# A change to a kernel

A Trainium2 kernel in Tile for eight cores. Each change is traced through the code before it is run; then its result is given, and at the end why.

## The inputs

From the reference program:

~~~python
kernel_name = 'mk_adaln_d1_jaxref_r8_807a4a'
~~~

The reference program's inputs, by name, type and shape, before any split over the cores:

~~~text
L0_attn_x: bfloat16 [16, 256, 128]
L0_attn_W_Q: bfloat16 [128, 128]
L0_attn_W_K: bfloat16 [128, 128]
L0_attn_W_V: bfloat16 [128, 128]
L0_attn_W_O: bfloat16 [128, 128]
L0_ffn_ln_w: bfloat16 [128]
L0_ffn_Wg: bfloat16 [128, 8]
L0_ffn_bg: bfloat16 [8]
L0_ffn_W1a: bfloat16 [8, 128, 512]
L0_ffn_b1a: bfloat16 [8, 512]
L0_ffn_W1b: bfloat16 [8, 128, 512]
L0_ffn_b1b: bfloat16 [8, 512]
L0_ffn_W2: bfloat16 [8, 512, 128]
L0_ffn_b2: bfloat16 [8, 128]
L0_c: bfloat16 [16, 128]
L0_wmod: bfloat16 [128, 768]
~~~

## The kernel

This version passes the check below.

~~~python
from contextlib import ExitStack
import numpy as np
import ml_dtypes
import concourse.bass as bass
import concourse.tile as tile
from concourse import mybir
F32, BF, F16 = mybir.dt.float32, mybir.dt.bfloat16, mybir.dt.float16
A = mybir.AluOpType
AX = mybir.AxisListType
AF = mybir.ActivationFunctionType
def input_shard_spec():
    eight = ("core_a", "core_b", "hbm")
    return {"L0_attn_x": (eight, None, None), "L0_c": (eight, None)}
def _tables():
    theta = 1.0 / 10000.0 ** (np.arange(0, 8, 2, dtype=np.float32) / 8)
    ang = np.outer(np.arange(256, dtype=np.float32), theta)
    ang = np.concatenate([ang, ang], -1)
    cos, sin = np.cos(ang).T, np.sin(ang).T
    tq = np.concatenate([cos, sin, cos, sin], 0)
    tk = np.concatenate([cos, cos, sin, sin], 0)
    return np.stack([np.tile(tq, (4, 1)), np.tile(tk, (4, 1))], 1).astype(np.float16)
def _selections():
    ident = np.eye(128, dtype=np.float32)
    flip = np.zeros((8, 8), np.float32)
    for i in range(4):
        flip[i + 4, i] = -1.0
        flip[i, i + 4] = 1.0
    plain = np.eye(8, dtype=np.float32)
    sel = np.zeros((2, 128, 512), np.float32)
    for h in range(16):
        g, j = divmod(h, 4)
        c0 = g * 128 + j * 32
        for side, parts in enumerate(((plain, flip, plain, flip), (plain, plain, flip, flip))):
            for k, part in enumerate(parts):
                sel[side, 8 * h : 8 * h + 8, c0 + 8 * k : c0 + 8 * k + 8] = part
    return np.concatenate([ident, sel[0], sel[1]], 1).astype(ml_dtypes.bfloat16)
def _masks():
    big = -1e30
    k = np.arange(32)[:, None, None]
    j = np.arange(4)[None, :, None]
    n = np.arange(128)[None, None, :]
    a1 = np.where(32 * j + k > n, big, 0.0)
    rep = np.tile(np.eye(32)[:, None, :], (1, 4, 1))
    oh = np.zeros((32, 4, 128))
    for g in range(4):
        oh[g, g, :] = -1.0
    one = np.concatenate([m.reshape(32, -1) for m in (a1[:, 0:1], rep, oh, a1[:, 1:])], 1)
    a2 = np.where(n > 32 * j + k, big, 0.0).reshape(32, -1)
    tiled = np.tile(one, (4, 1))
    return np.concatenate([tiled[:, 0:768], np.tile(a2, (4, 1)), tiled[:, 768:]], 1).astype(ml_dtypes.bfloat16)
def kernel(tc: tile.TileContext, ins: dict, outs: list) -> None:
    nc = tc.nc
    x_in, out = ins["L0_attn_x"], outs[0]
    V, S, G, T = nc.vector, nc.scalar, nc.gpsimd, nc.tensor
    SCALE = float(1.0 / np.sqrt(8.0))
    SPLIT = 4
    tab_d = nc.inline_tensor(_tables(), name="rope_tables")
    sel_d = nc.inline_tensor(_selections(), name="selections")
    msk_d = nc.inline_tensor(_masks(), name="masks")
    with tc.sbuf_pool(name="const", bufs=1) as C, tc.sbuf_pool(name="work", bufs=2) as W, tc.psum_pool(
        name="ps", bufs=2
    ) as PS, ExitStack() as order:
        EN = mybir.EngineType
        order.enter_context(tc.manual_schedule(engines={EN.PE, EN.DVE, EN.Activation}))
        early = ExitStack()
        PR = early.enter_context(tc.psum_pool(name="pr", bufs=3))
        def ring(name="r"):
            return PR.tile([128, 2, 512], F32, tag="r", bufs=3, name=name)
        experts = {}
        def bank(name, dt=F32):
            return experts["pool"].tile([128, 512 if dt == F32 else 1024], dt, tag="c", bufs=6, name=name)
        def extra(dt=F32, name="m"):
            return bank(name, dt) if experts else small(dt, name)
        def small(dt=F32, name="m"):
            return PS.tile([128, 512 if dt == F32 else 1024], dt, tag="m", bufs=2, name=name)
        x = C.tile([128, 2, 2, 128], BF, name="x")
        nc.sync.dma_start(out=x[:], in_=x_in.rearrange("b (p i) d -> p b i d", i=2))
        cT = C.tile([128, 2], BF, name="cT")
        S.dma_start(out=cT[:], in_=ins["L0_c"].rearrange("b d -> d b"))
        S.preload_act_table_set("exp_and_others")
        sel = C.tile([128, 1152], BF, name="sel")
        wqkvo = C.tile([128, 4, 128], BF, name="wqkvo")
        wmod = C.tile([128, 768], BF, name="wmod")
        tab = C.tile([128, 2, 256], F16, name="tab")
        msk = C.tile([128, 1664], BF, name="msk")
        nc.sync.dma_start(out=wmod[:, 0:256], in_=ins["L0_wmod"][:, 0:256])
        nc.sync.dma_start(out=sel[:], in_=sel_d[:, :])
        nc.sync.dma_start(out=wqkvo[:, 0, :], in_=ins["L0_attn_W_Q"][:, :])
        nc.sync.dma_start(out=wqkvo[:, 1, :], in_=ins["L0_attn_W_K"][:, :])
        nc.sync.dma_start(out=tab[:], in_=tab_d[:, :, :])
        nc.sync.dma_start(out=wqkvo[:, 2, :], in_=ins["L0_attn_W_V"][:, :])
        nc.sync.dma_start(out=wqkvo[:, 3, :], in_=ins["L0_attn_W_O"][:, :])
        nc.sync.dma_start(out=msk[:, 0:1408], in_=msk_d[:, 0:1408])
        nc.sync.dma_start(out=wmod[:, 256:768], in_=ins["L0_wmod"][:, 256:768])
        rep = msk[:, 128:256].rearrange("p (g n) -> p g n", g=4)
        oh = msk[:, 256:768].rearrange("p (g n) -> p g n", g=4)
        a2 = msk[:, 768:1280].rearrange("p (j n) -> p j n", j=4)
        a1 = [msk[:, 0:128]] + [msk[:, 1280 + 128 * k : 1408 + 128 * k] for k in range(3)]
        lnw = C.tile([128, 1], BF, name="lnw")
        nc.sync.dma_start(out=lnw[:], in_=ins["L0_ffn_ln_w"].rearrange("(d one) -> d one", one=1))
        wg = C.tile([128, 8], BF, name="wg")
        nc.sync.dma_start(out=wg[:], in_=ins["L0_ffn_Wg"][:, :])
        bg = C.tile([128, 8], BF, name="bg")
        nc.sync.dma_start(out=bg[:], in_=ins["L0_ffn_bg"][:].partition_broadcast(128))
        w1a = [C.tile([128, 512], BF, name=f"w1a{e}") for e in range(8)]
        w1b = [C.tile([128, 512], BF, name=f"w1b{e}") for e in range(8)]
        w2 = [C.tile([128, 4, 128], BF, name=f"w2{e}") for e in range(8)]
        b1a = C.tile([128, 8, 4], BF, name="b1a")
        b1b = C.tile([128, 8, 4], BF, name="b1b")
        b2 = C.tile([8, 128], BF, name="b2")
        nc.sync.dma_start(out=b1a[:], in_=ins["L0_ffn_b1a"].rearrange("e (p c) -> p e c", c=4))
        nc.sync.dma_start(out=b1b[:], in_=ins["L0_ffn_b1b"].rearrange("e (p c) -> p e c", c=4))
        nc.sync.dma_start(out=b2[:], in_=ins["L0_ffn_b2"][:, :])
        for e in range(8):
            nc.sync.dma_start(out=w1a[e][:], in_=ins["L0_ffn_W1a"][e])
            nc.sync.dma_start(out=w1b[e][:], in_=ins["L0_ffn_W1b"][e])
            nc.sync.dma_start(out=w2[e][:], in_=ins["L0_ffn_W2"][e].rearrange("(p c) d -> p c d", c=4))
        nc.sync.dma_start(out=msk[:, 1408:1664], in_=msk_d[:, 1408:1664])
        wz = C.tile([128, 512], BF, name="wz")
        V.memset(wz[:], 0.0)
        pwz = small(name="pwz")
        def warm(p, n):
            for _ in range(n):
                T.matmul(p[:, 0:512], wz[:, 0:128], wz[:], start=True, stop=True, skip_group_check=True)
        warm(pwz, 8)
        ident = sel[:, 0:128]
        id16 = C.tile([128, 128], F16, name="id16")
        zero = C.tile([128, 1], F32, name="zero")
        one16 = C.tile([128, 1], F16, name="one16")
        V.memset(one16[:], 1.0)
        va = [C.tile([128, 2, 16, 9], F16, name=f"va{b}") for b in range(2)]
        mz = [[C.tile([128, 256], BF, name=f"mz{b}{h}") for h in range(2)] for b in range(2)]
        for b in range(2):
            for h in range(2):
                G.memset(mz[b][h][:], 0.0)
            G.memset(va[b][:], 1.0)
        st = C.tile([128, 2, 2, 6], F32, name="st")
        mv = C.tile([128, 2, 2, 2], F32, name="mv")
        z = [C.tile([128, 2, 128], F16, name=f"z{b}") for b in range(2)]
        mhalf = C.tile([128, 2], F32, name="mhalf")
        biast = C.tile([128, 1], F32, name="biast")
        BIAS = float(72.0 / SCALE)
        V.memset(biast[:], BIAS)
        V.memset(mhalf[:], -0.5)
        def rsqrt(dst, src, eps):
            V.tensor_scalar_add(dst, src, float(eps))
            G.tensor_tensor(dst, dst, mhalf[:], A.pow)
        def ln1(b):
            rs = C.tile([128, 2], F32, name=f"rs{b}")
            for i in range(2):
                V.bn_stats(st[:, b, i, :], x[:, b, i, :])
            yield
            for i in range(2):
                V.bn_aggr(mv[:, b, i, :], st[:, b, i, :])
            yield
            rsqrt(rs[:], mv[:, b, :, 1], 1e-5)
            yield
            for i in range(2):
                V.tensor_scalar(z[b][:, i, :], x[:, b, i, :], mv[:, b, i, 0:1], rs[:, i : i + 1], A.subtract, A.mult)
                yield
        n0, n1 = ln1(0), ln1(1)
        cs = C.tile([128, 2], F32, name="cs")
        sc = C.tile([128, 2], F16, name="sc")
        scb = C.tile([128, 2, 128], F16, name="scb")
        mT = C.tile([128, 4], F32, name="modT")
        S.activation(cs[:], cT[:], AF.Exp, scale=-1.0)
        next(n0)
        next(n0)
        V.tensor_scalar_add(cs[:], cs[:], 1.0)
        next(n0)
        V.reciprocal(cs[:], cs[:])
        next(n1)
        V.tensor_mul(sc[:], cs[:], cT[:])
        G.tensor_copy(scb[:], sc[:].unsqueeze(2).to_broadcast([128, 2, 128]))
        next(n1)
        V.tensor_copy(id16[:], ident)
        next(n1)
        pm = small(name="pm")
        for k in range(2):
            T.matmul(pm[:, 2 * k : 2 * k + 2], wmod[:, k * 128 : (k + 1) * 128], sc[:], start=k == 0, stop=k == 1, skip_group_check=True)
        next(n0)
        next(n0)
        V.tensor_copy(mT[:, 0:2], pm[:, 0:2])
        V.tensor_scalar_add(mT[:, 2:4], pm[:, 2:4], 1.0)
        warm(pwz, 1)
        next(n1)
        wqk = C.tile([128, 2, 512], BF, name="wqk")
        wv = C.tile([128, 128], BF, name="wv")
        woT = C.tile([128, 128], F32, name="woT")
        def weights():
            p = ring("pw")
            for i in range(2):
                T.matmul(p[:, i, :], wqkvo[:, i, :], sel[:, 128 + 512 * i : 640 + 512 * i], start=True, stop=True)
            S.copy(wqk[:, 0, :], p[:, 0, :])
            S.copy(wqk[:, 1, :], p[:, 1, :])
            pvo = small(name="pvo")
            T.matmul(pvo[:, 0:128], wqkvo[:, 2, :], ident, start=True, stop=False, skip_group_check=True)
            T.matmul(pvo[:, 128:256], wqkvo[:, 3, :], ident, start=False, stop=True, skip_group_check=True)
            S.copy(wv[:], pvo[:, 0:128])
            S.copy(woT[:], pvo[:, 128:256])
        h1 = [C.tile([128, 256], F16, name=f"h1{b}") for b in range(2)]
        qt = [C.tile([128, 4, 256], F16, name=f"qt{b}") for b in range(2)]
        kt = [C.tile([128, 4, 256], F16, name=f"kt{b}") for b in range(2)]
        def h1_of(b):
            pz = small(F16, "pz")
            for i in range(2):
                T.transpose(pz[:, i * 128 : (i + 1) * 128], z[b][:, i, :], id16[:])
            dst = h1[b][:].rearrange("d (p i) -> d i p", i=2)
            src = pz[:, 0:256].rearrange("d (i p) -> d i p", i=2)
            if b == 0:
                V.tensor_scalar(dst, src, mT[:, 2 + b : 3 + b], mT[:, b : b + 1], A.mult, A.add)
            else:
                S.activation(dst, src, AF.Identity, bias=mT[:, b : b + 1], scale=mT[:, 2 + b : 3 + b])
        def proj(b, side):
            p = ring("pqk")
            for g in range(4):
                T.matmul(p[:, g // 2, (g % 2) * 256 : (g % 2) * 256 + 256], wqk[:, side, g * 128 : (g + 1) * 128], h1[b][:], start=g % 2 == 0, stop=g % 2 == 1, skip_group_check=True)
            return p[:].rearrange("p k (g s) -> p (k g) s", g=2)
        def tabb(side, lo, hi):
            return tab[:, side : side + 1, lo:hi].to_broadcast([128, 4, hi - lo])
        def rope(dst, src, side, lo, hi):
            V.tensor_tensor(dst[:, :, lo:hi], src[:, :, lo:hi], tabb(side, lo, hi), A.mult)
        def p1_mm(b, h):
            slot = ring("p1")
            warm(slot[:, 0, :], 3 * (b + h == 0))
            for i in range(2):
                at = [slot[:, jj, :].rearrange("p (g i t) -> p g i t", g=4, i=2)[:, :, i, :] for jj in range(2)]
                for g in range(4):
                    for jj in range(2):
                        r = slice(64 * h + 32 * jj, 64 * h + 32 * jj + 32)
                        T.matmul(at[jj][:, g, :], qt[b][r, g, i * 128 : (i + 1) * 128], kt[b][r, g, 0:64], start=i + g == 0, stop=i == 1 and g == 3, skip_group_check=True)
                for c in range(2 - 2 * i):
                    for jj in range(2):
                        r = slice(64 * h + 32 * jj, 64 * h + 32 * jj + 32)
                        T.matmul(at[jj][:, :, 32 * c : 32 * c + 32], a1[c][r, :], rep[r, :, :], start=False, stop=False, skip_group_check=True)
            return slot
        def p1_max(b, h, slot):
            dst = mz[b][h][:].rearrange("p (j k) -> p j k", j=4)[:, 2 * h : 2 * h + 2, 0:8]
            V.tensor_reduce(dst, slot[:].rearrange("p b (k t) -> p b k t", k=8), AX.X, A.max)
        mrow = [[C.tile([128, 2, 128], BF, name=f"mrow{b}{h}") for h in range(2)] for b in range(2)]
        def m_rows(b, h, bias, src=None, act=False):
            pt = small(BF, "pt")
            for i in range(2):
                T.transpose(pt[:, i * 128 : (i + 1) * 128], mz[b][h if src is None else src][:].rearrange("p (c i) -> p i c", i=2)[:, i, :], ident)
            r = slice(64 * h, 64 * h + 64)
            src_ = pt[r, 0:256].rearrange("p (i s) -> p i s", i=2)
            if act:
                S.activation(mrow[b][h][r, :, :], src_, AF.Identity, bias=biast[r, :])
            else:
                V.tensor_scalar_add(mrow[b][h][r, :, :], src_, bias)
        def p1_true(b):
            for i in range(2):
                for tb in range(i + 1):
                    for j in range(4):
                        p = bank("p1")
                        r = slice(32 * j, 32 * j + 32)
                        for g in range(4):
                            T.matmul(p[:, g * 128 : (g + 1) * 128], qt[b][r, g, i * 128 : (i + 1) * 128], kt[b][r, g, tb * 128 : (tb + 1) * 128], start=g == 0, stop=g == 3 and tb != i, skip_group_check=True)
                        if tb == i:
                            for jt in range(4):
                                T.matmul(p[:].rearrange("p (g n) -> p g n", g=4)[:, :, 32 * jt : 32 * jt + 32], a1[jt][r, :], rep[r, :, :], start=False, stop=jt == 3, skip_group_check=True)
                        dst = mz[b][0][:].rearrange("p (j g i) -> p j g i", j=4, i=2)[:, j, 0:4, i]
                        ms = W.tile([128, 4], F32, name="ms")
                        V.tensor_reduce(ms[:], p[:].rearrange("p (g t) -> p g t", g=4), AX.X, A.max)
                        if tb == 0:
                            V.tensor_copy(dst, ms[:])
                        else:
                            V.tensor_tensor(dst, dst, ms[:], A.max)
        avs, o16 = {}, {}
        den = C.tile([128, 2, 2], F32, name="den")
        def half(b, i, tb, h, wide=True):
            if wide:
                slot = ring("p2")
                at = [slot[:, jj, :] for jj in range(2)]
            else:
                at = [bank("p2")[:] for _ in range(2)]
            for g in range(4):
                for jj in range(2):
                    r = slice(64 * h + 32 * jj, 64 * h + 32 * jj + 32)
                    T.matmul(at[jj][:, g * 128 : (g + 1) * 128], kt[b][r, g, tb * 128 : (tb + 1) * 128], qt[b][r, g, i * 128 : (i + 1) * 128], start=g == 0, stop=False, skip_group_check=True)
            for g in range(4):
                for jj in range(2):
                    r = slice(64 * h + 32 * jj, 64 * h + 32 * jj + 32)
                    T.matmul(at[jj][:, g * 128 : (g + 1) * 128], oh[r, g, :], mrow[b][h][r, i, :], start=False, stop=g == 3 and i != tb, skip_group_check=True)
            if i == tb:
                for c in range(4):
                    for jj in range(2):
                        r = slice(64 * h + 32 * jj, 64 * h + 32 * jj + 32)
                        T.matmul(at[jj].rearrange("p (g n) -> p g n", g=4)[:, :, 32 * c : 32 * c + 32], a2[r, c, :], rep[r, :, :], start=False, stop=c == 3, skip_group_check=True)
            pe = W.tile([128, 8, 128], BF, name="pe", bufs=6)
            if wide:
                S.activation(pe[:], slot[:].rearrange("p j (g s) -> p (j g) s", g=4), AF.Exp, scale=SCALE)
            else:
                for jj in range(2):
                    S.activation(pe[:, 4 * jj : 4 * jj + 4, :], at[jj].rearrange("p (g s) -> p g s", g=4), AF.Exp, scale=SCALE)
            return pe
        def av_half(b, i, tb, h, pe):
            if i + h == 0:
                avs[b] = small(name="av")
            av = avs[b][:, 144 * i : 144 * i + 144]
            for jj in range(2):
                for g in range(4):
                    hd = 4 * g + 2 * h + jj
                    T.matmul(av[:, 9 * hd : 9 * hd + 9], pe[:, 4 * jj + g, :], va[b][:, tb, hd, :], start=i + tb + h + jj + g == 0, stop=i + tb + h + jj + g == 7, skip_group_check=True)
        def evacuate(b):
            avv = avs[b][:, 0:288].rearrange("p (h k) -> p h k", k=9)
            rd = W.tile([128, 32], F32, name="rd")
            V.reciprocal(rd[:], avv[:, :, 8])
            o = W.tile([128, 32, 8], F16, name="o")
            V.tensor_tensor(o[:], avv[:, :, 0:8], rd[:].unsqueeze(2).to_broadcast([128, 32, 8]), A.mult)
            V.tensor_reduce(den[:, b, :], avv[:, :, 8].rearrange("p (i h) -> p i h", i=2), AX.X, A.max)
            o16[b] = o
        x1 = [C.tile([128, 2, 128], F32, name=f"x1{b}") for b in range(2)]
        xnT = C.tile([128, 2, 256], F16, name="xnT")
        wgt = [C.tile([128, 2, 8], F32, name=f"wgt{b}") for b in range(2)]
        w16 = [C.tile([128, 2, 8], F16, name=f"w16{b}") for b in range(2)]
        acc = [C.tile([128, 2, 128], F32, name=f"acc{b}") for b in range(2)]
        def out_t(b):
            po = small(F16, "po")
            for i in range(2):
                T.transpose(po[:, i * 128 : (i + 1) * 128], o16[b][:, 16 * i : 16 * i + 16, :].rearrange("p h k -> p (h k)"), id16[:])
            oT = W.tile([128, 256], F16, name="oT")
            yield oT
            (S.copy if b else V.tensor_copy)(oT[:], po[:, 0:256])
            yield oT
            return oT
        def out_proj(b, oT):
            ov_ = oT[:].rearrange("d (p i) -> d i p", i=2)
            px = small(name="px")
            for i in range(2):
                T.matmul(px[:, i * 128 : (i + 1) * 128], ov_[:, i, :], wo[:, b, :], start=i == 0, stop=False, skip_group_check=True)
                T.matmul(px[:, i * 128 : (i + 1) * 128], ident, x[:, b, i, :], start=False, stop=i == 1, skip_group_check=True)
            return px
        def ln2(b, px):
            pv = px[:, 0:256].rearrange("p (i d) -> p i d", i=2)
            st2 = W.tile([128, 2, 6], F32, name="st2")
            mv2 = W.tile([128, 2, 2], F32, name="mv2")
            r2 = W.tile([128, 2], F32, name="r2")
            y = W.tile([128, 2, 128], F32, name="y")
            h = W.tile([128, 2, 128], F16, name="h")
            ss = W.tile([128, 2], F32, name="ss")
            xn = W.tile([128, 2, 128], F16, name="xn")
            for i in range(2):
                V.bn_stats(st2[:, i, :], pv[:, i, :])
            for i in range(2):
                V.bn_aggr(mv2[:, i, :], st2[:, i, :])
            rsqrt(r2[:], mv2[:, :, 1], 1e-5)
            yield
            for i in range(2):
                V.scalar_tensor_tensor(y[:, i, :], pv[:, i, :], mv2[:, i, 0:1], cb1[:, b, :], A.subtract, A.mult)
            yield
            for i in range(2):
                V.scalar_tensor_tensor(h[:, i, :], y[:, i, :], r2[:, i : i + 1], sb[:, b, :], A.mult, A.add)
            yield
            for i in range(2):
                sq = W.tile([128, 128], F16, name="sq")
                V.scalar_tensor_tensor(sq[:], h[:, i, :], 1.0, h[:, i, :], A.mult, A.mult, accum_out=ss[:, i : i + 1])
            yield
            rsqrt(ss[:], ss[:], 128.0 * float(np.finfo(np.float32).eps))
            (S.copy if b else V.tensor_copy)(x1[b][:], pv)
            yield
            for i in range(2):
                V.tensor_scalar(xn[:, i, :], h[:, i, :], ss[:, i : i + 1], None, A.mult)
            yield
            pt = extra(F16, "pxn")
            for i in range(2):
                T.transpose(pt[:, i * 128 : (i + 1) * 128], xn[:, i, :], id16[:])
            yield
            if b:
                S.activation(xnT[:, b, :], pt[:, 0:256], AF.Copy, scale=lnw2[:])
            else:
                V.tensor_scalar(xnT[:, b, :], pt[:, 0:256], lnw2[:], None, A.mult)
            yield
        wT = C.tile([8, 2, 256], F16, name="wT")
        pls = {}
        def router(b):
            pl = extra(name="pl")
            pls[b] = pl
            for i in range(2):
                T.matmul(pl[:, 8 * i : 8 * i + 8], xnT[:, b, i * 128 : (i + 1) * 128], wg[:], start=i == 0, stop=False, skip_group_check=True)
            yield
            lg = W.tile([128, 2, 8], F32, name="lg")
            top = W.tile([128, 2, 8], F32, name="top")
            nv = W.tile([128, 2], F32, name="nv")
            ex = W.tile([128, 2, 8], F32, name="ex")
            V.tensor_tensor(lg[:], pl[:, 0:16].rearrange("p (i e) -> p i e", i=2), bg[:].unsqueeze(1).to_broadcast([128, 2, 8]), A.add)
            yield
            for i in range(2):
                V.max(top[:, i, :], lg[:, i, :])
            yield
            V.tensor_tensor(nv[:], top[:, :, 0], top[:, :, 1], A.add)
            yield
            V.scalar_tensor_tensor(ex[:], nv[:].unsqueeze(2).to_broadcast([128, 2, 8]), -0.5, lg[:], A.mult, A.add)
            yield
            S.activation(ex[:], ex[:], AF.Tanh, bias=zero[:])
            yield
            V.tensor_scalar(ex[:], ex[:], 0.5, 0.5, A.mult, A.add)
            yield
            for i in range(2):
                V.scalar_tensor_tensor(wgt[b][:, i, :], lg[:, i, :], top[:, i, 1:2], ex[:, i, :], A.is_ge, A.mult)
            yield
            V.tensor_copy(w16[b][:], wgt[b][:])
            yield
        def gates_t():
            pw = extra(F16, "pw")
            for b in range(2):
                for i in range(2):
                    T.transpose(pw[0:8, b * 256 + i * 128 : b * 256 + (i + 1) * 128], w16[b][:, i, :], id16[:])
            yield
            S.copy(wT[:], pw[0:8, 0:512].rearrange("e (b s) -> e b s", b=2))
            yield
        def add_bias(b):
            pb = extra(name="pb")
            for i in range(2):
                T.matmul(pb[:, i * 128 : (i + 1) * 128], wT[:, b, i * 128 : (i + 1) * 128], b2[:], start=i == 0, stop=i == 1, skip_group_check=True)
            yield
            bt = W.tile([128, 2, 128], F32, name="bt")
            S.copy(bt[:], pb[:, 0:256].rearrange("p (i d) -> p i d", i=2))
            G.tensor_tensor(acc[b][:], acc[b][:], bt[:], A.add)
            yield
        modb = C.tile([128, 2, 4, 128], F32, name="modb")
        qk1 = [C.tile([128, 4, 256], F16, name=f"qk1{k}") for k in range(2)]
        def piece(side, half_):
            p = small(name="pq")
            for k in range(2):
                g = 2 * half_ + k
                T.matmul(p[:, k * 256 : k * 256 + 256], wqk[:, side, g * 128 : (g + 1) * 128], h1[1][:], start=k == 0, stop=k == 1, skip_group_check=True)
            S.copy(qk1[side][:, 2 * half_ : 2 * half_ + 2, :], p[:].rearrange("p (g s) -> p g s", g=2))
        def modulation(b):
            pmb = small(name="pmb")
            T.matmul(pmb[:], scb[:, b, :], wmod[:, 256:768], start=True, stop=True)
            S.copy(modb[:, b, :, :], pmb[:].rearrange("p (k d) -> p k d", k=4))
        def vals(b):
            pv = small(name="pv")
            for i in range(2):
                T.matmul(pv[:, i * 128 : (i + 1) * 128], h1[b][:, i * 128 : (i + 1) * 128], wv[:], start=i == 0, stop=i == 1, skip_group_check=True)
            S.copy(va[b][:, :, :, 0:8], pv[:, 0:256].rearrange("p (q h i) -> p q h i", q=2, h=16))
        ga = C.tile([128, 2, 128], F32, name="ga")
        gb = C.tile([128, 2, 128], F32, name="gb")
        wo = C.tile([128, 2, 128], F16, name="wo")
        cb1 = C.tile([128, 2, 128], F16, name="cb1")
        sb = C.tile([128, 2, 128], F16, name="sb")
        lnw2 = C.tile([128, 1], F32, name="lnw2")
        G.tensor_scalar(lnw2[:], lnw[:], float(np.sqrt(128.0)), None, A.mult)
        def clamp(E, dst, raw, nm):
            pos = C.tile(list(dst.shape), F32, name=nm + "pos")
            hi = C.tile(list(dst.shape), F32, name=nm + "hi")
            lo = C.tile(list(dst.shape), F32, name=nm + "lo")
            E.tensor_scalar(pos[:], raw, 0.0, 0.5, A.is_ge, A.mult)
            E.tensor_scalar(hi[:], raw, 0.25, -0.25, A.max, A.add)
            E.tensor_scalar(lo[:], raw, -0.25, 0.25, A.min, A.add)
            E.tensor_scalar(pos[:], pos[:], 1.0, -0.25, A.mult, A.add)
            E.tensor_tensor(hi[:], hi[:], lo[:], A.add)
            E.tensor_tensor(dst, hi[:], pos[:], A.add)
        def gates_attn(b):
            clamp(V, ga[:, b, :], modb[:, b, 0, :], f"ga{b}")
            G.tensor_tensor(wo[:, b, :], woT[:], ga[:, b, :], A.mult)
            G.tensor_scalar(cb1[:, b, :], modb[:, b, 2, :], 1.0, None, A.add)
            G.tensor_copy(sb[:, b, :], modb[:, b, 1, :])
            clamp(G, gb[:, b, :], modb[:, b, 3, :], f"gb{b}")
        def go(n):
            pe[n] = half(*seq[n])
        def av(n):
            av_half(*seq[n], pe[n])
            b = seq[n][0]
            for _ in range(HEAT):
                T.matmul(avs[b][:, 288:512], wz[:, 0:128], wz[:, 0:224], start=False, stop=False, skip_group_check=True)
        pe = {}
        seq = [(b, i, tb, h) for b in range(2) for h in range(2) for i, tb in ((0, 0), (1, 0), (1, 1))]
        HEAT = 2
        h1_of(0)
        weights()
        next(n1)
        pq = proj(0, 0)
        h1_of(1)
        pk = proj(0, 1)
        rope(qt[0], pq, 0, 0, 128)
        rope(kt[0], pk, 1, 0, 64)
        rope(qt[0], pq, 0, 128, 256)
        piece(0, 0)
        s0 = p1_mm(0, 0)
        rope(kt[0], pk, 1, 64, 128)
        p1_max(0, 0, s0)
        s0 = p1_mm(0, 1)
        piece(0, 1)
        piece(1, 0)
        piece(1, 1)
        vals(0)
        m_rows(0, 0, BIAS, act=True)
        p1_max(0, 1, s0)
        go(0)
        rope(kt[0], pk, 1, 128, 256)
        go(1)
        m_rows(0, 1, BIAS)
        V.tensor_tensor(qt[1][:], qk1[0][:], tabb(0, 0, 256), A.mult)
        V.tensor_tensor(kt[1][:], qk1[1][:], tabb(1, 0, 256), A.mult)
        go(2)
        av(0)
        modulation(0)
        go(3)
        av(1)
        s1 = p1_mm(1, 0)
        p1_max(1, 0, s1)
        go(4)
        av(2)
        vals(1)
        gates_attn(0)
        m_rows(1, 0, BIAS)
        go(5)
        av(3)
        s1 = p1_mm(1, 1)
        p1_max(1, 1, s1)
        go(6)
        av(4)
        m_rows(1, 1, BIAS)
        go(7)
        av(5)
        evacuate(0)
        modulation(1)
        go(8)
        t0 = out_t(0)
        next(t0)
        oT0 = next(t0)
        av(6)
        l0 = ln2(0, out_proj(0, oT0))
        next(l0)
        go(9)
        av(7)
        next(l0)
        next(l0)
        next(l0)
        go(10)
        av(8)
        next(l0)
        gates_attn(1)
        go(11)
        av(9)
        next(l0)
        av(10)
        hot = ring("hot")
        def heat(n):
            for _ in range(n):
                T.matmul(hot[:, 0, :], wz[:, 0:128], wz[:], start=True, stop=True, skip_group_check=True)
        next(l0)
        next(l0)
        heat(2)
        av(11)
        S.activation(zero[:], wz[:, 0:1], AF.Silu)
        evacuate(1)
        t1_ = out_t(1)
        heat(2)
        next(t1_)
        oT1 = next(t1_)
        wgb = [[C.tile([128, 2, 128], F32, name=f"wgb{b}{k}") for k in range(1 + 2 * b)] for b in range(2)]
        t1 = [C.tile([128, 2, 128], F32, name=f"t1{b}") for b in range(2)]
        mine = [C.tile([128, 2, 128], BF, name=f"mine{b}") for b in range(2)]
        early.close()
        experts["pool"] = order.enter_context(tc.psum_pool(name="pe", bufs=6))
        def ab_mm(e, c, lo, n):
            both_ = n == 256
            if both_:
                c_ = bank("ab")
                p = c_[:, 0:n], c_[:, n : 2 * n]
            else:
                p = bank("a")[:], bank("b")[:]
            xs = xnT[:].rearrange("p b s -> p (b s)")[:, lo : lo + n]
            if lo == 0 and n == 256:
                T.matmul(p[0], wz[:, 0:128], wz[:, 0:256], start=True, stop=True, skip_group_check=True)
            T.matmul(p[0], w1a[e][:].rearrange("p (f c) -> p c f", c=4)[:, c, :], xs, start=True, stop=not both_, skip_group_check=True)
            T.matmul(p[1], w1b[e][:].rearrange("p (f c) -> p c f", c=4)[:, c, :], xs, start=not both_, stop=True, skip_group_check=True)
            return p
        def ab_glu(p, e, c, n, keep=None, between=(), m=0):
            s_ = W.tile([128, 512], F16, name="s_", bufs=4)
            S.activation(s_[:, 0:n], p[0], AF.Silu, bias=b1a[:, e, c : c + 1])
            for f in between:
                f()
            u_ = W.tile([128, 512], F16, name="u_", bufs=8) if keep is None else keep[m % 2][c]
            V.scalar_tensor_tensor(u_[:, 0:n], p[1], b1b[:, e, c : c + 1], s_[:, 0:n], A.add, A.mult)
            return u_
        def gate_rows(b, e, k):
            G.tensor_tensor(wgb[b][k][:], gb[:, b : b + 1, :].to_broadcast([128, 2, 128]), wgt[b][:, :, e : e + 1].to_broadcast([128, 2, 128]), A.mult)
        def residual(b):
            G.tensor_tensor(t1[b][:], acc[b][:], gb[:, b : b + 1, :].to_broadcast([128, 2, 128]), A.mult)
            G.tensor_tensor(t1[b][:], t1[b][:], x1[b][:], A.add)
        def down(py, e, us, bs, cs_):
            nt = 2 * len(bs)
            for q in range(nt):
                for c in cs_:
                    T.matmul(py[:, q * 128 : (q + 1) * 128], us[c][:, q * 128 : (q + 1) * 128], w2[e][:, c, :], start=q + c == 0, stop=q == nt - 1 and c == 3, skip_group_check=True)
        ready = {}
        def close(b):
            V.tensor_tensor(mine[b][:], ready[b][:], t1[b][:], A.add)
        def gate(e, py, bs, k, act):
            b = bs[k]
            src = py[:, 256 * k : 256 * k + 256].rearrange("p (i d) -> p i d", i=2)
            first_ = e == 0 and b == 0 or e == SPLIT and b == 1
            yw = acc[b] if first_ else W.tile([128, 2, 128], F32, name="yw", bufs=7)
            kind = ends.get((e, b))
            if kind is not None:
                V.tensor_tensor(yw[:], src, wgb[b][kind][:], A.mult)
                if kind == 0:
                    ready[b] = yw
                    if b:
                        close(b)
                else:
                    (V if kind == 1 else G).tensor_tensor(t1[b][:], t1[b][:], yw[:], A.add)
                return
            if act:
                for i in range(2):
                    S.activation(yw[:, i, :], src[:, i, :], AF.Copy, scale=wgt[b][:, i, e : e + 1])
            else:
                V.tensor_tensor(yw[:], src, wgt[b][:, :, e : e + 1].to_broadcast([128, 2, 128]), A.mult)
            if not first_:
                G.tensor_tensor(acc[b][:], acc[b][:], yw[:], A.add)
        carry = [[C.tile([128, 256], F16, name=f"carry{m}{c}") for c in range(4)] for m in range(2)]
        steps = [(e, 0, 256, (0,)) for e in range(SPLIT)] + [(e, 0, 512, (0, 1)) for e in range(SPLIT, 8)] + [(e, 256, 256, (1,)) for e in range(SPLIT)]
        us = {}
        def slots(lo, hi, hooks, begun=()):
            begun = list(begun)
            pys = {}
            for k in range(lo, hi):
                m, c = divmod(k, 4)
                e, at, n, bs = steps[m]
                p = begun.pop(0) if begun else ab_mm(e, c, at, n)
                us[k] = ab_glu(p, e, c, n, carry if m >= SPLIT - 2 and m < SPLIT else None, hooks.get((k, 0), ()), m)
                if k >= 4:
                    finish_step((k - 4) // 4, (k % 4,), pys)
                for f in hooks.get((k, 1), ()):
                    f()
                for d in (k - 7, k - 9):
                    if d >= 0 and d % 4 == 0 and (d == k - 9) == (len(steps[d // 4][3]) == 2):
                        gates_of(d // 4, pys, True)
            if hi == 4 * len(steps):
                for q in (0, 2):
                    finish_step(len(steps) - 1, (q, q + 1), pys)
                gates_of(len(steps) - 1, pys, True)
        def finish_step(m, cs_, pys):
            e, at, n, bs = steps[m]
            if cs_[0] == 0:
                pys[m] = small(name="py")
            for _ in range({0: 3, 1: 2}.get(m, 0)):
                if cs_[0]:
                    T.matmul(pys[m][:, 256:512], wz[:, 0:128], wz[:, 0:256], start=False, stop=False, skip_group_check=True)
            down(pys[m], e, {c: us[4 * m + c] for c in cs_}, bs, cs_)
            if cs_[-1] == 3:
                gates_of(m, pys, False)
        def on_act(m, k):
            return len(steps[m][3]) == 2 and k == 1 or len(steps[m][3]) == 1 and (m % 2 == 0 or m < SPLIT)
        def gates_of(m, pys, act):
            e, at, n, bs = steps[m]
            for k in range(len(bs)):
                if on_act(m, k) and (e, bs[k]) not in ends:
                    if act:
                        gate(e, pys[m], bs, k, True)
                elif not act:
                    gate(e, pys[m], bs, k, False)
        ends = {(7, 0): 0, (SPLIT - 3, 1): 2, (SPLIT - 2, 1): 1, (SPLIT - 1, 1): 0}
        flag = C.tile([1, 1], mybir.dt.int32, name="flag")
        bad = C.tile([128, 4], F16, name="bad")
        def unsafe():
            T.matmul(pls[0][0:1, 16:20], one16[:], bad[:], start=False, stop=True, skip_group_check=True)
            yield
            V.tensor_reduce(flag[:], pls[0][0:1, 16:20], AX.X, A.max)
            yield
        def ahead(n):
            return [ab_mm(0, c, 0, 256) for c in range(n)]
        def step(g):
            return lambda: next(g)
        begun = ahead(1)
        V.tensor_scalar(bad[:], den[:].rearrange("p b i -> p (b i)"), 1e36, None, A.is_gt)
        L, R0, R1, U = (step(g) for g in (ln2(1, out_proj(1, oT1)), router(0), router(1), unsafe()))
        R0()
        U()
        slots(
            0,
            16,
            {
                (0, 1): [L],
                (1, 0): [L],
                (1, 1): [L, R0, L],
                (2, 0): [R0, U],
                (2, 1): [L, R0],
                (3, 0): [R0],
                (3, 1): [R0],
                (4, 0): [L],
                (4, 1): [R0],
                (5, 0): [R0],
                (5, 1): [R0],
                (6, 1): [L],
                (7, 1): [L],
                (10, 1): [R1],
                (11, 1): [R1],
                (12, 0): [R1],
                (12, 1): [R1],
                (13, 0): [R1],
                (13, 1): [R1],
                (14, 1): [R1],
                (15, 0): [R1],
                (15, 1): [R1],
            },
            begun,
        )
        every = [C.tile([128, 8, 256], BF, name=f"every{b}") for b in range(2)]
        ov = out.rearrange("(r b) (p i) d -> b p r (i d)", b=2, i=2)
        def finish(cc):
            def send(b):
                cc.remote_dma_broadcast_einops(every[b][:], mine[b][:].rearrange("p i d -> p (i d)"), remote_sem=cc.sems[b], repeat="R p f -> S p R f")
            G1, B0, B1 = step(gates_t()), step(add_bias(0)), step(add_bias(1))
            slots(
                16,
                48,
                {
                    (17, 1): [G1],
                    (18, 1): [G1],
                    (20, 1): [lambda: gate_rows(0, 7, 0)],
                    (21, 1): [B0],
                    (22, 1): [B0],
                    (26, 1): [B1],
                    (27, 1): [B1],
                    (32, 1): [lambda: residual(0)],
                    (38, 1): [lambda: close(0), lambda: send(0)],
                    (37, 1): [lambda: gate_rows(1, SPLIT - 1, 0), lambda: gate_rows(1, SPLIT - 2, 1), lambda: gate_rows(1, SPLIT - 3, 2)],
                    (40, 1): [lambda: residual(1)],
                },
            )
            send(1)
        with tc.collective(replica_groups=[list(range(8))], shared_outs=[every[0][:], every[1][:]], sems=2) as cc:
            reg = nc.values_load(flag[0:1, 0:1], min_val=0, max_val=512)
            with tc.If(reg == 0, preferred_fallthrough_block=True) as safe:
                finish(cc)
            with safe.Else():
                for b in range(2):
                    p1_true(b)
                    for h in range(2):
                        m_rows(b, h, 0.0, 0)
                    for h in range(2):
                        for i, tb in ((0, 0), (1, 0), (1, 1)):
                            av_half(b, i, tb, h, half(b, i, tb, h, False))
                    evacuate(b)
                    for g in (ln2(b, out_proj(b, list(out_t(b))[-1])), router(b)):
                        for _ in g:
                            pass
                slots(0, 16, {})
                finish(cc)
            for b in range(2):
                cc.wait_inc(cc.sems[b], 16, acquire=[every[b][:]])
        for b in range(2):
            for k in range(2):
                (nc.sync, nc.scalar)[k * b].dma_start(out=ov[b, :, 4 * k : 4 * k + 4], in_=every[b][:, 4 * k : 4 * k + 4, :])
~~~

## The check

Each version is built for the chip and then run in the instruction-level simulator with its race detector on. The run must end, and the outputs must be finite and agree with the reference within bounds. A version can fail by a data race, a semaphore race, a deadlock, NaN or inf, wrong values, a read of memory that it has not written, or a refusal by the build. The simulator fills memory that was never written with NaN and refuses most reads of bytes that still belong to an earlier tile. Tile gives a tile its slot at its first write; tiles of one tag take their slots in the order in which the code first writes them, while other ready work may be reordered; a deadlock over slots is found when the kernel is built.

## Change 1, to the kernel above

~~~diff
--- before.py
+++ after.py
@@ -176,23 +176,21 @@
         V.tensor_copy(id16[:], ident)
         next(n1)
         pm = small(name="pm")
+        wqk = C.tile([128, 2, 512], BF, name="wqk")
+        wv = C.tile([128, 128], BF, name="wv")
+        woT = C.tile([128, 128], F32, name="woT")
+        pw = ring("pw")
+        def weights(i):
+            T.matmul(pw[:, i, :], wqkvo[:, i, :], sel[:, 128 + 512 * i : 640 + 512 * i], start=True, stop=True)
+            S.copy(wqk[:, i, :], pw[:, i, :])
         for k in range(2):
             T.matmul(pm[:, 2 * k : 2 * k + 2], wmod[:, k * 128 : (k + 1) * 128], sc[:], start=k == 0, stop=k == 1, skip_group_check=True)
         next(n0)
         next(n0)
         V.tensor_copy(mT[:, 0:2], pm[:, 0:2])
         V.tensor_scalar_add(mT[:, 2:4], pm[:, 2:4], 1.0)
-        warm(pwz, 1)
-        next(n1)
-        wqk = C.tile([128, 2, 512], BF, name="wqk")
-        wv = C.tile([128, 128], BF, name="wv")
-        woT = C.tile([128, 128], F32, name="woT")
-        def weights():
-            p = ring("pw")
-            for i in range(2):
-                T.matmul(p[:, i, :], wqkvo[:, i, :], sel[:, 128 + 512 * i : 640 + 512 * i], start=True, stop=True)
-            S.copy(wqk[:, 0, :], p[:, 0, :])
-            S.copy(wqk[:, 1, :], p[:, 1, :])
+        weights(0)
+        def output_weights():
             pvo = small(name="pvo")
             T.matmul(pvo[:, 0:128], wqkvo[:, 2, :], ident, start=True, stop=False, skip_group_check=True)
             T.matmul(pvo[:, 128:256], wqkvo[:, 3, :], ident, start=False, stop=True, skip_group_check=True)
@@ -222,7 +220,7 @@
             V.tensor_tensor(dst[:, :, lo:hi], src[:, :, lo:hi], tabb(side, lo, hi), A.mult)
         def p1_mm(b, h):
             slot = ring("p1")
-            warm(slot[:, 0, :], 3 * (b + h == 0))
+            warm(slot[:, 0, :], 2 * (b + h == 0))
             for i in range(2):
                 at = [slot[:, jj, :].rearrange("p (g i t) -> p g i t", g=4, i=2)[:, :, i, :] for jj in range(2)]
                 for g in range(4):
@@ -422,6 +420,7 @@
         qk1 = [C.tile([128, 4, 256], F16, name=f"qk1{k}") for k in range(2)]
         def piece(side, half_):
             p = small(name="pq")
+            warm(p, 2 if (side, half_) == (0, 1) else 0)
             for k in range(2):
                 g = 2 * half_ + k
                 T.matmul(p[:, k * 256 : k * 256 + 256], wqk[:, side, g * 128 : (g + 1) * 128], h1[1][:], start=k == 0, stop=k == 1, skip_group_check=True)
@@ -469,12 +468,14 @@
         seq = [(b, i, tb, h) for b in range(2) for h in range(2) for i, tb in ((0, 0), (1, 0), (1, 1))]
         HEAT = 2
         h1_of(0)
-        weights()
+        weights(1)
+        next(n1)
         next(n1)
         pq = proj(0, 0)
         h1_of(1)
+        rope(qt[0], pq, 0, 0, 128)
         pk = proj(0, 1)
-        rope(qt[0], pq, 0, 0, 128)
+        output_weights()
         rope(kt[0], pk, 1, 0, 64)
         rope(qt[0], pq, 0, 128, 256)
         piece(0, 0)
@@ -483,33 +484,33 @@
         p1_max(0, 0, s0)
         s0 = p1_mm(0, 1)
         piece(0, 1)
-        piece(1, 0)
-        piece(1, 1)
-        vals(0)
         m_rows(0, 0, BIAS, act=True)
         p1_max(0, 1, s0)
+        piece(1, 0)
         go(0)
         rope(kt[0], pk, 1, 128, 256)
+        piece(1, 1)
+        m_rows(0, 1, BIAS)
         go(1)
-        m_rows(0, 1, BIAS)
         V.tensor_tensor(qt[1][:], qk1[0][:], tabb(0, 0, 256), A.mult)
         V.tensor_tensor(kt[1][:], qk1[1][:], tabb(1, 0, 256), A.mult)
+        vals(0)
         go(2)
+        modulation(0)
         av(0)
-        modulation(0)
+        s1 = p1_mm(1, 0)
+        p1_max(1, 0, s1)
         go(3)
         av(1)
-        s1 = p1_mm(1, 0)
-        p1_max(1, 0, s1)
+        gates_attn(0)
         go(4)
         av(2)
-        vals(1)
-        gates_attn(0)
         m_rows(1, 0, BIAS)
+        s1 = p1_mm(1, 1)
+        p1_max(1, 1, s1)
         go(5)
         av(3)
-        s1 = p1_mm(1, 1)
-        p1_max(1, 1, s1)
+        vals(1)
         go(6)
         av(4)
         m_rows(1, 1, BIAS)
@@ -518,30 +519,29 @@
         evacuate(0)
         modulation(1)
         go(8)
+        av(6)
         t0 = out_t(0)
         next(t0)
         oT0 = next(t0)
-        av(6)
-        l0 = ln2(0, out_proj(0, oT0))
-        next(l0)
         go(9)
         av(7)
-        next(l0)
-        next(l0)
+        l0 = ln2(0, out_proj(0, oT0))
         next(l0)
         go(10)
         av(8)
         next(l0)
+        next(l0)
+        next(l0)
         gates_attn(1)
         go(11)
         av(9)
+        next(l0)
         next(l0)
         av(10)
         hot = ring("hot")
         def heat(n):
             for _ in range(n):
                 T.matmul(hot[:, 0, :], wz[:, 0:128], wz[:], start=True, stop=True, skip_group_check=True)
-        next(l0)
         next(l0)
         heat(2)
         av(11)
~~~

### Trace

1. Hunks in order.
   - Hunk 1: `weights` becomes `weights(i)` on one ring tile `pw` (two banks). `weights(0)` is issued right after the `mT` writes. `warm(pwz, 1)` and one `next(n1)` go, and `output_weights()` takes the `pvo` part (tag "m").
   - Hunk 2: `warm` in `p1_mm` drops from 3 to 2 matmuls.
   - Hunk 3: `piece(0, 1)` gains two warm matmuls on its own "m" tile.
   - Hunk 4: `weights(1)`, two `next(n1)`, the first rope before `proj(0, 1)`, then `output_weights()`.
   - Hunk 5: `piece`, `vals`, `modulation`, `p1_mm(1, h)`, `m_rows` and `gates_attn(0)` are reordered among the `go`/`av` calls.
   - Hunk 6: `av(6)` moves before `out_t(0)`, `out_proj(0, ...)` moves after `av(7)`, and the `next(l0)` calls are redistributed.

2. `ln1` has five segments: stats, aggr, rsqrt, z for i=0, z for i=1. For `n1`, three `next(n1)` calls come before `pm`. The fourth was after `warm(pwz, 1)` and the fifth after `weights()`. The new text has both after `weights(1)`, so the total is still five. Both halves of `z[1]` are written before `h1_of(1)` transposes them. `n0` keeps its five calls before `h1_of(0)`.

3. Are `wqk`, `wv` and `woT` written before use? `weights(0)` fills `wqk[:, 0, :]` and `weights(1)` fills `wqk[:, 1, :]`. `proj(0, 0)` reads side 0 and `proj(0, 1)` reads side 1, both later. `output_weights()` writes `wv` before `vals(0)` and `woT` before `gates_attn(0)`. In `pw`, each half is a 2 KiB bank of its own, so the `start=True` of i=1 does not clear the bits of bank 0.

4. Ring slots (three of two banks): `pw`, q, k, then `p1(0,0)` in the slot of `pw`, whose last reader is the copy of `weights(1)`. `p1(0,1)` follows q, whose two ropes are already issued. `go(0)` can take the slot of `p1(0,0)` after `p1_max(0, 0, s0)`. Should it have to wait for k, the last k rope on DVE depends on nothing from `go(0)`. No cycle appears there.

5. Tag "m" has two slots. Early order: `pwz`, `pm`, pz0, pz1, `pvo`, pq, pq, pt, pq, pq, pt, pv, pmb, then `avs[0]` in `av(0)`. Each short tile has its reader issued before the second tile after it. While `avs[0]` is held, pt, pv, pt and pmb alternate in the other slot. `evacuate(0)` precedes `av(6)`, which allocates `avs[1]`. Then po, px and pxn take the other slot in turn: po is read by the `oT0` copy before px, and px by the `x1[0]` copy before pxn. No slot cycle is found.

6. The warm matmuls in `piece(0, 1)` write the whole bank of `p` from the zero tile `wz`. The k=0 matmul has `start=True` and the k=1 matmul then overwrites where bits are clear: `first_mm` clears the whole bank's bits in the quadrants written, as the Trainium skill's PSUM page states. Both column ranges end with correct data.

7. `p1_mm(1, 0)` is now before `go(3)`. Its `qt[1]` and `kt[1]` come from the two `V.tensor_tensor` calls after `go(1)`, and all four `piece` calls feeding `qk1` are earlier. `m_rows(1, 0, BIAS)` still follows `p1_max(1, 0, s1)` and precedes `go(6)`. `vals(0)` precedes `av(0)`, and `vals(1)` precedes `av(6)`. `modulation(0)` precedes `gates_attn(0)`. These reads are covered.

8. Is `ln2(0, ...)` still run to its end? Its segments are: (1) stats and rsqrt of r2, (2) y, (3) h, (4) sq, (5) rsqrt of ss and x1, (6) xn, (7) the transposes into `pt`, (8) the write of `xnT[:, b, :]`. Eight `next` calls are needed to execute the eighth. As a cross-check, the hook table for b=1 calls `L` at (0,1), (1,0), (1,1) twice, (2,1), (4,0), (6,1) and (7,1): eight.

9. Counting `next(l0)` before the change: one after `out_proj`, three after `av(7)`, one after `av(8)`, one after `av(9)`, two after `def heat`: eight. After the change: one after `l0 = ln2(...)`, three after `av(8)`, two after `av(9)`, one after `def heat`: seven. The hunk removes four such lines and adds three.

10. The seventh call stops at the `yield` after `T.transpose(pt[...], xn[:, i, :], id16[:])`. The line `V.tensor_scalar(xnT[:, b, :], pt[:, 0:256], lnw2[:], None, A.mult)` for b=0 never runs. Does anything advance `l0` later? `L` is built from `ln2(1, out_proj(1, oT1))`, and no printed line after `heat(2)` names `l0`. The Else branch makes a new generator, but only at run time in the unsafe case and after the first expert reads.

11. Who reads those bytes? `begun = ahead(1)` calls `ab_mm(0, 0, 0, 256)`, whose `xs` is columns 0 to 255 of the flattened `xnT`, exactly `xnT[:, 0, :]`. It is the moving operand of the `w1a` and `w1b` matmuls. `R0()` then runs the router's `xnT[:, b, i * 128 : (i + 1) * 128]` matmul with b=0. `xnT` is a bufs=1 constant with no other writer of that half; its b=1 half is written only later, by `L`. PE therefore reads SBUF that nothing wrote, on every schedule.

12. Ranking: the missing eighth step is certain and is met at the first expert matmul. NaN in products and outputs would follow from that same read, so the unwritten read comes first. No race or slot cycle was found. The forecast is a failure by a read of never-written memory, with NaN as its nearest alternative name.

Verdict before the run: it reads memory that it has not written, or goes out of bounds (chance of passing: 3 in 100).

### Result

The version read memory that it had not written, or went out of bounds.

~~~text
concourse.bass_interp.WorkerFailure: Worker process crashed during simulation: 1 (exit code 1), 2 (exit code 1), 3 (exit code 1), 4 (exit code 1), 5 (exit code 1), 6 (exit code 1), 7 (exit code 1), 8 (exit code 1)
Worker 1 raised RuntimeError: Attempt to read data for sbuf tensor xnT_273 (id: 81) accessed memory that's uninitialized
(The other workers' errors are in this exception's `raised`, and on stderr.)
~~~

## Trying a fix

Steps 8 to 11 found it: the `xnT_273` that worker 1 reports as uninitialized is `xnT`, whose b=0 half only the eighth `next(l0)` writes, and seven remain. A repair must supply that call before `ahead(1)`; just before `heat(2)` and `av(11)`, it directly follows the seventh segment's transposes.

~~~diff
--- before.py
+++ after.py
@@ -544,4 +544,5 @@
                 T.matmul(hot[:, 0, :], wz[:, 0:128], wz[:], start=True, stop=True, skip_group_check=True)
         next(l0)
+        next(l0)
         heat(2)
         av(11)
~~~

The count becomes 1 + 3 + 2 + 2 = 8, so `xnT[:, 0, :]` is written before the first expert matmul and the router read it. The tile `pxn` now also has its reader issued before `out_t(1)` takes an "m" slot, while `avs[1]` holds the other. No ninth call exhausts the generator. The remaining risk is a race from the reordered attention calls that the early crash hid; the recount of both rings found no slot fault. Chance of passing: 92 in 100.

The patched version passed the check.

The run confirms that the restored call cures the unwritten read; the patched version was not run on a chip. It gives up one deleted line of the change; right after `av(11)` is likewise ahead of the readers. In the cause, "only the eighth `next(l0)` writes" is false: the Else arm's `ln2(b, ...)` does too, later. In the forecast, "while `avs[1]` holds the other" holds only up to `evacuate(1)`, which reads it last and stands before `out_t(1)` in code order.

## Why change 1 failed

A generator emits its instructions only as far as it is advanced, as the code's `yield` lines show, and the message shows that the simulator refuses a read of unwritten SBUF. Before the change the full count of `next(l0)` protected the readers. A chip would be harmed too (not run): the router and experts of batch row 0 would use whatever bytes lay in that SBUF, with no producer to wait for.

The trace in hindsight. The forecast was right, and by the real cause; steps 8, 9 and 11 decided it. Step 11's "on every schedule" holds, since no write stands ahead of the readers. Step 11 is false in "no other writer of that half", and incomplete where it names `L` for the b=1 half: the Else arm's `ln2(b, ...)` writes both halves, after those readers. Step 10 is false in "only at run time": that generator is made and traced when the kernel is built, and only the run of its instructions depends on the unsafe case, so "never runs" holds only of the safe path.

Step 5 is inexact in "While `avs[0]` is held, pt, pv, pt and pmb": in code order pmb of `modulation(1)` comes after `evacuate(0)`, which holds the last reads of `avs[0]`, and before `av(6)`. This leaves the slot argument intact, as the one reader of pmb, `S.copy`, follows at once. Its pxn does take tag "m", through `extra`, because `experts` is still empty.

The patched version keeps all other reorderings, which settles the doubts about ring and "m" slots as far as the check goes.

To carry over. When a change moves `next` calls of a generator that emits instructions, count its segments and the calls before and after. Then check that each segment's write, here the last one's to `xnT[:, 0, :]`, is emitted before its first reader.
